# A change to a kernel

A Trainium2 kernel in raw Bass. Each change is traced through the code before it is run; then its result is given, and at the end why.

## The inputs

From the reference program:

~~~python
kernel_name = 'mk_perceiver_d2_seqx_r4_0a54f1'
~~~

The reference program's inputs, by name, type and shape:

~~~text
x: float32 [2, 256, 256]
ctx_1024: float32 [2, 4096, 256]
mask_BxS2_bk1: bool [2, 4096]
L0_xattn_Wq: float32 [256, 256]
L0_xattn_Wk: float32 [256, 256]
L0_xattn_Wv: float32 [256, 256]
L0_xattn_Wo: float32 [256, 256]
L0_attn_W_qkv: float32 [256, 768]
L0_attn_u_qkv: float32 [768]
L0_attn_sigma_qkv: float32 [1]
L0_attn_W_proj: float32 [256, 256]
L0_attn_u_proj: float32 [256]
L0_attn_sigma_proj: float32 [1]
L0_ffn_P_w: float32 [64, 256]
L0_ffn_U1: float32 [12, 64]
L0_ffn_U2: float32 [12, 64]
L0_ffn_U3: float32 [12, 64]
L0_ffn_W1: float32 [12, 256, 256]
L0_ffn_W2: float32 [12, 256, 256]
L0_ffn_b2: float32 [12, 256]
L1_xattn_Wq: float32 [256, 1024]
L1_xattn_bq: float32 [1024]
L1_xattn_Wk: float32 [256, 1024]
L1_xattn_bk: float32 [1024]
L1_xattn_Wv: float32 [256, 1024]
L1_xattn_bv: float32 [1024]
L1_xattn_Wo: float32 [1024, 256]
L1_xattn_bo: float32 [256]
L1_xattn_ln_gamma: float32 [256]
L1_xattn_ln_beta: float32 [256]
L1_attn_Wq: float32 [256, 256]
L1_attn_Wk: float32 [256, 256]
L1_attn_Wv: float32 [256, 256]
L1_attn_Wo: float32 [256, 256]
L1_ffn_w_gate: float32 [768, 256]
L1_ffn_w_up: float32 [768, 256]
L1_ffn_w_down: float32 [256, 768]
~~~

## The kernel

This version passes the check below. Parts that the changes do not touch are left out, as marked.

~~~python
import concourse.bass as bass
from concourse import mybir
from contextlib import ExitStack
F32 = mybir.dt.float32
F16 = mybir.dt.float16
BF16 = mybir.dt.bfloat16
U8 = mybir.dt.uint8
ALU = mybir.AluOpType
ACT = mybir.ActivationFunctionType
AX = mybir.AxisListType
P = 128
B = 2
SQ = 256
NT = B * SQ // P
TOK = B * SQ
D = 256
KT = D // P
SK = 4096
NH = 16
CH = 512
NCH = B * SK // CH
def hold(eng, sem, value, passed):
    eng.wait_ge(sem, value)
    eng.sem_inc(passed, 1)
class Chip:
    def __init__(self, nc, ctx):
# ... lines 27 to 29 left out
        self.s_ps = [self.s_all[:, 0:1024], self.s_all[:, 1024:2048]]
        self.s_banks = [self.s_all[:, i * 512:(i + 1) * 512] for i in range(4)]
        self.a_ps = [self.psum("a0", 512), self.psum("a1", 512)]
        self.o_ps = [self.psum("o0", 512), self.psum("o1", 512)]
# ... lines 34 to 38 left out
        self.ident = self.sb("ident", [P, P], F32)
        self.ones = self.sb("ones", [P, P], F32)
        self.half = self.sb("half", [P, 8], F32)
    def psum(self, name, cols):
        return self.ctx.enter_context(self.nc.psum_tensor(name, [P, cols], F32))
    def sb(self, name, shape, dt, scope=None):
        return (scope or self.ctx).enter_context(self.nc.sbuf_tensor(name, shape, dt))
    def sem(self, name):
        self.sems.append(self.sem_scope.enter_context(self.nc.semaphore(name)))
        return self.sems[-1]
# ... lines 49 to 52 left out
            def _(pool):
                for s in sems[0::4]:
                    pool.sem_clear(s)
            @block.vector
            def _(dve):
                for s in sems[1::4]:
                    dve.sem_clear(s)
            @block.scalar
            def _(act):
                for s in sems[2::4]:
                    act.sem_clear(s)
            @block.tensor
            def _(pe):
                for s in sems[3::4]:
                    pe.sem_clear(s)
        self.sem_scope.close()
def load_constants(chip, x_dram, query_weight, context):
    nc = chip.nc
    loaded, made = chip.sem("x_loaded"), chip.sem("const_made")
    with nc.Block() as block:
        @block.sync
        def _(sp):
            sp.dma_start(chip.x[:], x_dram.rearrange("(t p) d -> p t d", p=P)).then_inc(loaded, 16)
            query_weight.loads(sp)
            context.first_loads(sp)
            sp.wait_ge(loaded, 16)
        @block.gpsimd
        def _(pool):
            pool.memset(chip.ones[:], 1.0).then_inc(made, 1)
            pool.memset(chip.half[:], -0.5).then_inc(made, 1)
            pool.memset(chip.ident[:], 0.0).then_inc(made, 1)
            pool.wait_ge(made, 3)
            pool.affine_select(out=chip.ident[:], in_=chip.ident[:], compare_op=ALU.not_equal, fill=1.0,
                               base=0, pattern=[[-1, P]], channel_multiplier=1).then_inc(made, 1)
def layer_norm(chip, tag, after=()):
# ... lines 88 to 97 left out
            def _(sp):
                for p in after:
                    p.loads(sp)
# ... lines 101 to 116 left out
            def _(pool):
                pool.wait_ge(var, 1)
                pool.tensor_tensor(rs[:], ve[:], chip.half[:, 0:NT], ALU.pow).then_inc(rstd, 1)
            @block.tensor
            def _(pe):
                pe.wait_ge(xn_done, NT)
                for k in range(KT):
                    for t in range(NT):
                        last = pe.transpose(chip.a_ps[k][:, t * P:(t + 1) * P],
                                            chip.xn[:, t, k * P:(k + 1) * P], chip.ident[:])
                    last.then_inc(tr, 1)
            @block.scalar
            def _(act):
                act.wait_ge(tr, 2)
                act.activation(chip.xnT[:, 1, :], chip.a_ps[1][:], ACT.Copy).then_inc(tr_out, 1)
class Prefetch:
    def __init__(self, chip, tag, scope, dram):
        self.src = dram.rearrange("(k p) n -> p k n", p=P)
        self.w = chip.sb(f"{tag}_pw", list(self.src.shape), F32, scope)
        self.loaded = chip.sem(f"{tag}_pld")
    def loads(self, sp):
        sp.dma_start(self.w[:], self.src).then_inc(self.loaded, 16)
    def work(self, pool):
        pass
class Context:
    def __init__(self, chip, scope, ctxT, weights, bias_k):
        self.weights, self.bias_k = weights, bias_k
        self.wf = [chip.sb(f"wf{i}", [P, KT, NH * hd], F32, scope) for i, hd in enumerate((16, 16, 64, 64))]
        self.bk = chip.sb("bk", [P, NH * 64 // P], F32, scope)
        self.cf = [chip.sb(f"cf{j}", [P, KT, CH], F32, scope) for j in range(2)]
        self.ctx_v = ctxT.rearrange("(k p) t -> p k t", p=P)
        self.bk_loaded = chip.sem("bk_loaded")
        self.w_loaded, self.c_loaded = [chip.sem(f"w_loaded{i}") for i in range(4)], [chip.sem(f"c_loaded{j}") for j in range(2)]
# ... lines 150 to 156 left out
def project_context(chip, context, mask, mask_out, scratch, beside):
# ... lines 158 to 162 left out
    VW = [min(512, d) for d in dims]
# ... lines 164 to 167 left out
    NTILE = len(tiles)
    NB = 4
    assert 2 * NTILE % NB == 0
    OUTS = 6
    PAIRS = NCH // 2
    with ExitStack() as scope:
# ... lines 174 to 187 left out
        c_hi, c_lo, passed = chip.sem("c_hi"), chip.sem("c_lo"), chip.sem("c_passed")
# ... lines 189 to 192 left out
        def halves(j, n):
            l, kind, m, s = tiles[n]
            bank = chip.banks[(j * NTILE + n) % NB]
            if kind == "k":
                return bank, kst[l][0][j][:, m, :], kst[l][1][j][:, m, :]
            hd, nh = hds[l], VW[l] // hds[l]
# ... lines 199 to 201 left out
        with nc.Block() as block:
            @block.sync
            def _(sp):
# ... lines 205 to 207 left out
                def step(it, j, last):
# ... lines 209 to 214 left out
                    for l in range(2):
# ... lines 216 to 219 left out
                        vd = scratch[l][1].rearrange("h p c e -> p h c e")
# ... lines 221 to 233 left out
            def _(pool):
                for l in range(2):
                    for j in range(2):
                        pool.memset(vst[l][j][:, :, :, 0:1], 1.0).then_inc(stage_free[j], 8)
                for side in beside:
                    side.work(pool)
            @block.tensor
            def _(pe):
                with pe.Fori(0, PAIRS) as it:
                    for j in range(2):
                        pe.wait_ge(c_lo, it * 2 + (j + 1))
                        for n, (l, kind, m, s) in enumerate(tiles):
# ... lines 246 to 248 left out
                            bank = chip.banks[(j * NTILE + n) % NB]
# ... lines 250 to 266 left out
            def _(act):
# ... lines 268 to 274 left out
                def step(it, j, last):
                    act.wait_ge(stage_free[j], it * (OUTS * 16) + 16)
                    for n, (l, kind, m, s) in enumerate(tiles):
# ... lines 278 to 284 left out
                        else:
                            act.activation(hi, src, ACT.Copy).then_inc(hi_done, 1)
# ... lines 287 to 292 left out
            def _(dve):
                dve.memset(chip.half[:, 7:8], -0.5).then_inc(lo_done, NB)
                for i in range(4):
                    dve.wait_ge(w_hi, i + 1)
                    dve.tensor_tensor(wl[i][:], wf[i][:], wh[i][:], ALU.subtract).then_inc(w_lo, 1)
                    if i == 1:
                        dve.wait_ge(c_hi, 1)
                        dve.tensor_tensor(clo[0][:], cf[0][:], chi[0][:], ALU.subtract).then_inc(c_lo, 1)
                dve.wait_ge(mask_in, 16)
                dve.tensor_scalar(m16[:], m8[:], 60000.0, -60000.0, ALU.mult, ALU.add).then_inc(mask_made, 1)
                def step(it, j, last):
                    for n, (l, kind, m, s) in enumerate(tiles):
                        if n == NTILE // 2 and not last:
                            dve.wait_ge(c_hi, it * 2 + (j + 2))
                            dve.tensor_tensor(clo[1 - j][:], cf[1 - j][:], chi[1 - j][:], ALU.subtract).then_inc(c_lo, 1)
                        dve.wait_ge(hi_done, tile_no(it, j, n + 1))
                        src, hi, lo = halves(j, n)
                        if l == 1 and kind == "k":
                            dve.scalar_tensor_tensor(out=lo, in0=src, scalar=bk[:, m:m + 1], in1=hi,
                                                     op0=ALU.add, op1=ALU.subtract).then_inc(lo_done, 1)
                        else:
                            dve.tensor_tensor(lo, src, hi, ALU.subtract).then_inc(lo_done, 1)
# ... lines 315 to 319 left out
def project_queries(chip, tag, weight, bias_q, hd, q_dram, early=None):
    nc = chip.nc
    MT = NH * hd // P
    with ExitStack() as scope:
# ... lines 324 to 327 left out
        loaded, ready, hi, lo, out = (chip.sem(f"{tag}_{n}") for n in ("ld", "rdy", "hi", "lo", "out"))
        with nc.Block() as block:
            @block.sync
            def _(sp):
                if bias_q is not None:
                    sp.dma_start(bq[:], bias_q).then_inc(loaded, 16)
                if early is not None:
                    early(sp)
                qd = q_dram.rearrange("h (m p) t -> h p m t", p=P)
                sp.wait_ge(hi, MT)
                sp.dma_start(qd[0], qh[:]).then_inc(out, 16)
                sp.wait_ge(lo, MT)
                sp.dma_start(qd[1], ql[:]).then_inc(out, 16)
                sp.wait_ge(out, 32)
            @block.tensor
            def _(pe):
                pe.wait_ge(weight.loaded, 16)
                for m in range(MT):
                    if m >= 4:
                        pe.wait_ge(lo, m - 3)
                    for k in range(KT):
                        last = pe.matmul(chip.banks[m % 4], w[:, k, m * P:(m + 1) * P], chip.xnT[:, k, :],
                                         start=(k == 0), stop=(k == KT - 1))
                    last.then_inc(ready, 1)
            @block.scalar
            def _(act):
                for m in range(MT):
                    act.wait_ge(ready, m + 1)
                    if bias_q is None:
                        act.activation(qh[:, m, :], chip.banks[m % 4], ACT.Copy).then_inc(hi, 1)
                    else:
                        if m == 0:
                            act.wait_ge(loaded, 16)
                        act.activation(qh[:, m, :], chip.banks[m % 4], ACT.Identity, bias=bq[:, m:m + 1]).then_inc(hi, 1)
            @block.vector
            def _(dve):
                for m in range(MT):
                    dve.wait_ge(hi, m + 1)
                    if bias_q is None:
                        dve.tensor_tensor(ql[:, m, :], chip.banks[m % 4], qh[:, m, :], ALU.subtract).then_inc(lo, 1)
                    else:
                        dve.scalar_tensor_tensor(out=ql[:, m, :], in0=chip.banks[m % 4], scalar=bq[:, m:m + 1],
                                                 in1=qh[:, m, :], op0=ALU.add, op1=ALU.subtract).then_inc(lo, 1)
class CrossBuffers:
    def __init__(self, chip, tag, hd, scope, q_dram, k_dram, v_dram):
        self.hd, self.q_dram, self.k_dram, self.v_dram = hd, q_dram, k_dram, v_dram
# ... lines 374 to 377 left out
        else:
            self.k1 = [chip.sb(f"{tag}_k1{w}", [P, SK], F16, scope) for w in range(4)]
            self.k2 = [chip.sb(f"{tag}_k2{w}", [KR, SK], F16, scope) for w in range(4)]
            self.q1 = [chip.sb(f"{tag}_q1{w}", [P, SQ], F16, scope) for w in range(4)]
        self.qa = [chip.sb(f"{tag}_qa{w}", [KR, SQ], F16, scope) for w in range(4)]
        self.qb = [chip.sb(f"{tag}_qb{w}", [KR, SQ], F16, scope) for w in range(4)]
        self.v = [chip.sb(f"{tag}_v{w}", [P, SK // P, 1 + 2 * hd], F16, scope) for w in range(4)]
        self.loaded = [chip.sem(f"{tag}_ld{w}") for w in range(4)]
        self.rows_in = [chip.sem(f"{tag}_rows{w}") for w in range(4)]
    def load_keys_values(self, eng, it, w):
        b, j, hd = w // 2, w % 2, self.hd
        keys, head = slice(b * SK, (b + 1) * SK), bass.ds(it * (2 * hd) + j * hd, hd)
        if hd == 16:
            places = ((self.k1[w], 0, 0), (self.k1[w], 16, 1), (self.k1[w], 32, 0))
        else:
            places = ((self.k1[w], 0, 0), (self.k1[w], 64, 1), (self.k2[w], 0, 0))
        for buf, at, half in places:
            eng.dma_start(buf[at:at + hd, :], self.k_dram[half, head, keys]).then_inc(self.loaded[w], 16)
        vd = self.v_dram[bass.ds(it * 2 + j, 1), :, b * (SK // P):(b + 1) * (SK // P), :]
        eng.dma_start(self.v[w][:], vd.rearrange("h p c e -> p (h c) e")).then_inc(self.loaded[w], 16)
    def load_queries(self, eng, it, w):
        b, j, hd = w // 2, w % 2, self.hd
        toks, head = slice(b * SQ, (b + 1) * SQ), bass.ds(it * (2 * hd) + j * hd, hd)
        if hd == 16:
            places = ((self.qa[w], 0, 0), (self.qa[w], 16, 0), (self.qa[w], 32, 1))
        else:
# ... lines 404 to 409 stand in the diff
    small = hd == 16
    GR = 8
    GK = SK // P // GR
    NA = 2 * SK // 512
    AI = NA + 1
    VC = 1 + 2 * hd
    NP = 8
    VL = 3
    W = 4
    PAIRS = NH // 2
    KR = 64 if small else 66
    MC = 49 if small else 64
    POOL_GROUPS = (1, 2, 4, 5, 6, 7) if small else (1, 2, 4, 5, 7)
    VECTOR_GROUPS = tuple(g for g in range(GR) if g not in POOL_GROUPS)
    with ExitStack() as scope:
        qa, qb, v, loaded, rows_in = buffers.qa, buffers.qb, buffers.v, buffers.loaded, buffers.rows_in
        if small:
            kbuf = buffers.k1
        else:
            k1, k2, q1 = buffers.k1, buffers.k2, buffers.q1
        prob = [chip.sb(f"{tag}_p{i}", [P, GK, SQ], F32, scope) for i in range(NP)]
        rest = [chip.sb(f"{tag}_r{i}", [P, GK, SQ], F16, scope) for i in range(NP)]
        mx = [chip.sb(f"{tag}_mx{i}", [P, 2, NA // 2], F32, scope) for i in range(2)]
        nm = [chip.sb(f"{tag}_nm{i}", [P, 2], F32, scope) for i in range(2)]
        nmh = [chip.sb(f"{tag}_nmh{i}", [P, 2], F16, scope) for i in range(2)]
        mcol = [chip.sb(f"{tag}_mcol{i}", [P, 2, P], F32, scope) for i in range(2)]
        rd = [chip.sb(f"{tag}_rd{i}", [P, 2], F32, scope) for i in range(2)]
        ov = [chip.sb(f"{tag}_ov{i}", [P, 2, hd], F32, scope) for i in range(2)]
        preset = [chip.sem(f"{tag}_preset{w}") for w in range(W)]
        s_ready, p_ready = chip.sem(f"{tag}_s"), chip.sem(f"{tag}_p")
        a_ready, a_done = chip.sem(f"{tag}_a"), chip.sem(f"{tag}_ad")
        rest_dve, rest_pool = chip.sem(f"{tag}_rv"), chip.sem(f"{tag}_rp")
        pv_done, o_step, m_step = chip.sem(f"{tag}_pv"), chip.sem(f"{tag}_o"), chip.sem(f"{tag}_m")
        NLOAD = 7
        PRESETS = 3 if small else 1
        ROWS = 48 if small else 16
        cleared, passed = chip.sem(f"{tag}_cleared"), chip.sem(f"{tag}_passed")
        SP_, PP_, AP_, OP_ = 2, NP, 2, 8
        NPOOL = len(POOL_GROUPS)
        def k_pass2(w, c):
            ks = slice(c * P, (c + 1) * P)
# ... lines 451 to 453 left out
        def k_pass1(w, qt, c):
            qs, ks = slice(qt * P, (qt + 1) * P), slice(c * 512, (c + 1) * 512)
# ... lines 456 to 462 left out
        def ahead(it, w, n):
            w += n
            if w >= W:
                w, it = w - W, it + 1
                if isinstance(it, int) and it >= PAIRS:
                    return None
            return it, w
# ... lines 470 to 498 left out
        def all_units(eng, body, first):
            first()
            body(0, 0)
            with eng.Fori(0, PAIRS - 1) as it:
                for w in range(1, W):
                    body(it, w)
                body(it + 1, 0)
            for w in range(1, W):
                body(PAIRS - 1, w)
        with nc.Block() as block:
            @block.sync
            def _(sp):
                for w in range(W):
                    sp.wait_ge(preset[w], PRESETS)
                    if small:
                        sp.dma_start(kbuf[w][48:49, :], mask_rows[w // 2:w // 2 + 1, :]).then_inc(rows_in[w], 16)
                        sp.dma_start(kbuf[w][49:51, :], key_rows).then_inc(rows_in[w], 16)
# ... lines 516 to 523 left out
                sp.wait_ge(pv_done, group_no(PAIRS - 1, W - 1, GR) + PP_)
            @block.tensor
            def _(pe):
                def scores(it, w, g, half):
# ... lines 528 to 552 left out
                def values(it, w, g, half):
# ... lines 554 to 584 left out
                def unit(it, w):
                    for g in range(GR):
                        u = (it, w) if g + 2 < GR else ahead(it, w, 1)
                        work = a_work(it, w, g)
# ... lines 589 to 633 left out
            def _(dve):
# ... lines 635 to 652 left out
                def output(it, w):
# ... lines 654 to 683 left out
                def unit(it, w):
                    for g in range(GR):
                        u = (it, w) if g + 1 < GR else ahead(it, w, 1)
                        work = a_work(it, w, g)
# ... lines 688 to 699 left out
def rows_project(chip, tag, src, dims, weight, finish, bias_in=None, after=()):
# ... lines 701 to 710 left out
            def _(sp):
                if bias_in is not None:
                    sp.dma_start(bi[:], bias_in).then_inc(bias_ld, 16)
                    weight.loads(sp)
                    sp.wait_ge(bias_ld, 16)
                for p in after:
                    p.loads(sp)
            @block.gpsimd
            def _(pool):
                for p in after:
                    p.work(pool)
# ... lines 722 to 737 left out
            def _(act):
                for k in range(K):
                    act.wait_ge(tr, k + 1)
                    if bias_in is None:
                        act.activation(srcT[:, k, :], tbank[k % 2][:], ACT.Copy).then_inc(tr_out, 1)
                    else:
                        if k == 0:
                            act.wait_ge(bias_ld, 16)
                        act.activation(srcT[:, k, :], tbank[k % 2][:], ACT.Identity, bias=bi[:, k:k + 1]).then_inc(tr_out, 1)
            @block.vector
            def _(dve):
                for t in range(NT):
                    dve.wait_ge(ready, t + 1)
                    finish(dve, t, done)
                dve.wait_ge(done, NT)
# ... lines 753 to 756 left out
class NormRows:
    def __init__(self, chip, scope, bo, gamma, beta):
        self.chip, self.src = chip, (bo, gamma, beta)
        self.rows = [chip.sb(f"nr_row{i}", [P, D], F32, scope) for i in range(3)]
        self.residual = chip.sb("nr_residual", [P, NT, D], F32, scope)
        self.shifted = chip.sb("nr_shifted", [P, NT, D], F32, scope)
        self.loaded, self.made = chip.sem("nr_ld"), chip.sem("nr_made")
    def wide(self, i):
        return self.rows[i][:].unsqueeze(1).to_broadcast([P, NT, D])
    def loads(self, sp):
        for r, d in zip(self.rows, self.src):
            sp.dma_start(r[:], d.partition_broadcast(P)).then_inc(self.loaded, 16)
    def work(self, pool):
# ... lines 770 to 782 left out
            def _(pool):
                pool.wait_ge(var, 1)
                pool.tensor_tensor(rs[:], ve[:], chip.half[:, 0:NT], ALU.pow).then_inc(rstd, 1)
# ... lines 786 to 805 left out
        self.chip, self.n, self.out = chip, n, out
# ... lines 807 to 813 left out
        self.loaded, self.step = chip.sem(f"{tag}_ld"), chip.sem(f"{tag}_step")
    def loads(self, sp):
        sp.dma_start(self.w[:], self.w_dram.rearrange("(k p) n -> p k n", p=P)).then_inc(self.loaded, 16)
        sp.dma_start(self.u[:], self.u_dram.partition_broadcast(P)).then_inc(self.loaded, 16)
        sp.dma_start(self.prm[:], self.sp_dram.partition_broadcast(P)).then_inc(self.loaded, 16)
# ... lines 819 to 826 left out
        def folded(t, width):
            while width > 1:
                h = width // 2
                link(pool.tensor_tensor(t[:, 0:h], t[:, 0:h], t[:, h:2 * h], ALU.add))
                if width % 2:
                    link(pool.tensor_tensor(t[:, 0:1], t[:, 0:1], t[:, 2 * h:width], ALU.add))
                width = h
# ... lines 834 to 853 left out
def self_attention(chip, tag, weights, select, att, beside, scale=None, mask=None, centre=None, scales=None):
# ... lines 855 to 873 left out
        nm = [chip.sb(f"{tag}_nm{i}", [P, 4], F32, scope) for i in range(4)]
# ... lines 875 to 901 left out
            def _(sp):
                sp.dma_start(sel[:], select.rearrange("c p m -> p c m")).then_inc(ld, 16)
                if mask is not None:
                    sp.dma_start(mk[:], mask).then_inc(ld, 16)
                if centre is not None:
                    sp.dma_start(cm[:], centre.rearrange("c p m -> p c m")).then_inc(ld, 16)
                for side in beside:
                    side.loads(sp)
                sp.wait_ge(ld, NLD)
            @block.gpsimd
            def _(pool):
                for side in beside:
                    side.work(pool)
# ... lines 915 to 1129 left out
class ExpertWeights:
    def __init__(self, chip, scope, w1T, w2T, pT, uT, b2, tri):
        L, DA = 12, 64
# ... lines 1133 to 1143 left out
        self.loaded, self.split = chip.sem("ew_ld"), chip.sem("ew_split")
    def loads(self, sp):
        for i in range(2):
            sp.dma_start(self.ws[i][:], self.src[i].rearrange("(k p) n -> p k n", p=P)).then_inc(self.loaded, 16)
        for place, source in self.router:
            sp.dma_start(place, source).then_inc(self.router_loaded, 16)
# ... lines 1150 to 1153 left out
    def work(self, pool):
        pool.wait_ge(self.loaded, 32)
        self.halve(pool, 0)
def experts(chip, tag, weights):
    nc = chip.nc
    L, DA = 12, 64
    NC3 = NT * 3
    with ExitStack() as scope:
# ... lines 1162 to 1177 left out
        PAIRS = L // 2
# ... lines 1179 to 1182 left out
            def _(pool):
                weights.halve(pool, 1)
# ... lines 1185 to 1303 left out
class DequantisedWeights:
    def __init__(self, chip, tag, scope, mats, outs):
# ... lines 1306 to 1311 left out
        self.loaded, self.step, self.scaled = (chip.sem(f"{tag}_{n}") for n in ("ld", "step", "scaled"))
# ... lines 1313 to 1324 left out
    def loads(self, sp):
        for i in range(3):
            sp.dma_start(self.flat(i), self.mats[i].rearrange("(o p) c -> p o c", p=P)).then_inc(self.loaded, 16)
# ... lines 1328 to 1335 left out
    def work(self, pool):
# ... lines 1337 to 1342 left out
        NBK = self.NBK
        for i in range(3):
            w, s, r = self.w[i], self.s[i], self.r[i]
            wide = lambda a: a[:].unsqueeze(2).to_broadcast([P, NBK, 32])
# ... lines 1347 to 1351 left out
def quantised_ffn(chip, tag, dequantised, upT, gateT, downT, out_dram):
    nc = chip.nc
    I6 = 6
    QM = 32767.0
    with ExitStack() as scope:
# ... lines 1357 to 1369 left out
        with nc.Block() as block:
            @block.vector
            def _(dve):
# ... lines 1373 to 1378 left out
                def scale(i, factor=1.0 / QM):
# ... lines 1380 to 1385 left out
                def qdq(i, t, src):
                    scale(i)
                    rounded(t, src, rc[:, i:i + 1])
                    dve.tensor_scalar(t, t, MAGIC, sc[:, i:i + 1], ALU.subtract, ALU.mult).then_inc(qd, 1)
                def chunk_maxima(first):
                    for n in range(first, first + I6):
                        dve.wait_ge(ev, n + 1)
                        dve.tensor_reduce(cm[:, n:n + 1], (gate if n < I6 else up)[:, n % I6, :], AX.X, ALU.max, apply_absolute_value=True).then_inc(cmd, 1)
                    dve.wait_ge(cmd, first + I6)
                    i = 1 + first // I6
                    dve.tensor_reduce(am[:, i:i + 1], cm[:, first:first + I6], AX.X, ALU.max).then_inc(amd, 1)
                dve.memset(magic[:], MAGIC).then_inc(magic_set, 1)
                dve.tensor_reduce(am[:, 0:1], chip.xnT[:], AX.XY, ALU.max, apply_absolute_value=True).then_inc(amd, 1)
# ... lines 1399 to 1407 left out
                dve.tensor_reduce(am[:, 3:4], gate[:], AX.XY, ALU.max, apply_absolute_value=True).then_inc(amd, 1)
# ... lines 1409 to 1412 left out
                dve.tensor_reduce(am[:, 4:5], gate[:], AX.XY, ALU.max, apply_absolute_value=True).then_inc(amd, 1)
# ... lines 1414 to 1418 left out
                dve.tensor_scalar(gate[:], gate[:], MAGIC, sc[:, 4:5], ALU.subtract, ALU.mult).then_inc(qd, 1)
                for t in range(NT):
                    dve.wait_ge(dn, t + 1)
                    dve.tensor_tensor(chip.x[:, t, :], chip.banks[t][:, 0:D], chip.x[:, t, :], ALU.add).then_inc(out, 1)
            @block.gpsimd
            def _(pool):
                for i in range(5):
                    pool.wait_ge(amd, i + 1)
                    pool.partition_all_reduce(ar[:, i:i + 1], am[:, i:i + 1], P, bass.bass_isa.ReduceOp.absmax).then_inc(ard, 1)
# ... lines 1428 to 1455 left out
            def _(act):
                for n, (_i, dst, srcs) in enumerate(jobs):
                    act.wait_ge(tr, n + 1)
                    act.activation(dst, chip.banks[4 + n % 4][:, 0:len(srcs) * P], ACT.Copy).then_inc(tro, 1)
                for n in range(2 * I6):
                    act.wait_ge(mm, n + 1)
                    act.activation((gate if n < I6 else up)[:, n % I6, :], chip.banks[n % 4], ACT.Copy).then_inc(ev, 1)
# ... lines 1463 to 1466 left out
                act.activation(sg[:], sg[:], ACT.Identity, bias=magic[:], scale=65536.0).then_inc(sgd, 1)
            @block.sync
            def _(sp):
                ov = out_dram.rearrange("(t p) d -> p t d", p=P)
                for t in range(NT):
                    sp.wait_ge(out, t + 1)
                    sp.dma_start(ov[:, t, :], chip.x[:, t, :]).then_inc(stored, 16)
                sp.wait_ge(stored, 16 * NT)
def perceiver(nc, t, out):
    with ExitStack() as ctx:
        chip = Chip(nc, ctx)
        scratch = [(nc.dram_tensor(f"keys{l}", [2, NH * hd, B * SK], F16).ap(),
                    nc.dram_tensor(f"values{l}", [NH, P, B * SK // P, 1 + 2 * hd], F16).ap())
                   for l, hd in enumerate((16, 64))]
        queries = [nc.dram_tensor(f"queries{l}", [2, NH * hd, TOK], F16).ap() for l, hd in enumerate((16, 64))]
        mask_out = nc.dram_tensor("mask_rows", [B, SK], F16).ap()
        sc = chip.sb("sn", [P, 2], F32)
        with ExitStack() as scope:
            spectral = [SpectralScale(chip, "sq", scope, t["s0w"], 3 * D, t["s0u"], t["s0s"], sc[:, 0:1]),
                        SpectralScale(chip, "sp", scope, t["s0p"], D, t["s0pu"], t["s0ps"], sc[:, 1:2])]
            context = Context(chip, scope, t["ctxT"], [(t["a0k"], t["a0v"]), (t["a1k"], t["a1v"])], t["a1bk"])
            with ExitStack() as inner:
                wq = Prefetch(chip, "q0", inner, t["a0q"])
                load_constants(chip, t["x"], wq, context)
                layer_norm(chip, "ln0")
                project_queries(chip, "q0", wq, None, 16, queries[0])
            project_context(chip, context, t["mask"], mask_out, scratch, spectral)
        with ExitStack() as block0:
            wo = Prefetch(chip, "o0", block0, t["a0o"])
            weights = [Prefetch(chip, f"s0{n}", block0, t[f"s0{n}"]) for n in "qkv"]
# ... lines 1497 to 1504 stand in the diff
                expert_weights = ExpertWeights(chip, scope, t["f0w1"], t["f0w2"], t["f0p"], t["f0u"], t["f0b"], t["tri"])
                att = chip.sb("att1", [P, NT, D], F32, scope)
                wo = Prefetch(chip, "o1", scope, t["s0p"])
                self_attention(chip, "s0", weights, t["select"], att, [expert_weights, wo], scale=sc[:, 0:1], mask=t["causal"])
                def finish(dve, n, done):
                    dve.scalar_tensor_tensor(out=chip.x[:, n, :], in0=chip.banks[n][:, 0:D], scalar=sc[:, 1:2],
                                             in1=chip.x[:, n, :], op0=ALU.mult, op1=ALU.add).then_inc(done, 1)
                rows_project(chip, "o1", att, D, wo, finish)
                layer_norm(chip, "ln2")
                experts(chip, "moe", expert_weights)
        chip.recycle_semaphores()
        with ExitStack() as scope:
            acc = chip.sb("acc1", [P, NT, D], F32, scope)
            att = chip.sb("att2", [P, NT, NH * 64], F32, scope)
            with ExitStack() as inner:
                buffers = CrossBuffers(chip, "x1", 64, inner, queries[1], *scratch[1])
                def early(sp):
                    for w in range(4):
                        sp.dma_start(buffers.k2[w][64:66, :], t["ones2"]).then_inc(buffers.rows_in[w], 16)
                        buffers.load_keys_values(sp, 0, w)
                with ExitStack() as innermost:
                    wq = Prefetch(chip, "q1", innermost, t["a1q"])
                    layer_norm(chip, "ln3", after=[wq])
                    project_queries(chip, "q1", wq, t["a1bq"], 64, queries[1], early)
                cross_attention(chip, "x1", buffers, att)
            wo = Prefetch(chip, "o2", scope, t["a1o"])
            rows = NormRows(chip, scope, t["a1bo"], t["a1g"], t["a1b"])
            def finish(dve, n, done):
                if n == 0:
                    dve.wait_ge(rows.made, 2)
                dve.tensor_tensor(acc[:, n, :], chip.banks[n][:, 0:D], rows.residual[:, n, :], ALU.add).then_inc(done, 1)
            rows_project(chip, "o2", att, NH * 64, wo, finish, bias_in=t["a1bv"], after=[rows])
            normed_output(chip, "no", acc, rows)
        with ExitStack() as scope:
            weights = [Prefetch(chip, f"s1{n}", scope, t[f"s1{n}"]) for n in "qkv"]
            wo = Prefetch(chip, "o3", scope, t["s1o"])
# ... lines 1541 to 1545 left out
            with ExitStack() as inner:
                att = chip.sb("att3", [P, NT, D], F32, inner)
# ... lines 1548 to 1551 left out
def kernel(**inputs):
    import numpy as np
    import concourse.bacc as bacc
    from concourse.bass_utils import run_bass_kernel_spmd
    def a(name):
        return np.asarray(inputs[name])
    def columns(name):
        return a(name).reshape(-1, P).T
    def pad_heads(w):
        out = np.zeros((w.shape[0], NH, 32), w.dtype)
        out[:, :, :16] = w.reshape(w.shape[0], NH, 16)
        return out.reshape(w.shape[0], NH * 32)
    centre = np.zeros((2, P, P), np.float32)
    for h in range(4):
        s = slice(32 * h, 32 * h + 16)
        centre[0, s, s] = np.eye(16) - 1 / 16
        centre[1, s, 32 * h + 16] = 1 / 15
    select = np.zeros((2, 2, 2, P, P), np.float16)
    for kind, halves in enumerate(((0, 0, 1), (0, 1, 0))):
        for at, half in enumerate(halves):
            for pair in range(2):
                for h in range(2):
                    i = 32 * (2 * pair + h)
# ... lines 1575 to 1587 stand in the diff
        "s0pu": a("L0_attn_u_proj"), "s0ps": a("L0_attn_sigma_proj"),
        "causal": np.triu(np.full((P, P), -1e30, np.float32), 1), "select": select,
        "f0p": a("L0_ffn_P_w").T, "f0u": np.concatenate([a("L0_ffn_U1"), a("L0_ffn_U2"), a("L0_ffn_U3")]).T,
        "f0w1": a("L0_ffn_W1").transpose(2, 0, 1).reshape(D, 12 * D),
        "f0w2": a("L0_ffn_W2").transpose(2, 0, 1).reshape(D, 12 * D), "f0b": a("L0_ffn_b2"),
        "tri": np.tril(np.ones((12, 12), np.float32), -1),
        "a1q": a("L1_xattn_Wq"), "a1bq": columns("L1_xattn_bq"), "a1k": a("L1_xattn_Wk"), "a1bk": columns("L1_xattn_bk"),
        "a1v": a("L1_xattn_Wv"), "a1bv": columns("L1_xattn_bv"), "a1o": a("L1_xattn_Wo"), "a1bo": a("L1_xattn_bo"),
        "a1g": a("L1_xattn_ln_gamma"), "a1b": a("L1_xattn_ln_beta"),
        "s1q": pad_heads(a("L1_attn_Wq")), "s1k": pad_heads(a("L1_attn_Wk")), "s1v": a("L1_attn_Wv"),
        "s1o": a("L1_attn_Wo"), "centre": centre,
        "f1g": a("L1_ffn_w_gate"), "f1u": a("L1_ffn_w_up"), "f1d": a("L1_ffn_w_down"),
    }
    nc = bacc.Bacc("TRN2", target_bir_lowering=False, num_devices=1)
    arrays, t = {}, {}
    for name, value in host.items():
        value = np.ascontiguousarray(value)
        arrays[f"in_{name}"] = value
        t[name] = nc.dram_tensor(f"in_{name}", value.shape, mybir.dt.from_np(value.dtype), kind="ExternalInput").ap()
    out = nc.dram_tensor("out_0", (TOK, D), F32, kind="ExternalOutput").ap()
    perceiver(nc, t, out)
    r = run_bass_kernel_spmd(nc, [arrays], core_ids=[0])
    return r.results[0]["out_0"].reshape(B, SQ, D)
~~~

## The check

Each version is built for the chip and then run in the instruction-level simulator with its race detector on. The run must end, and the outputs must be finite and agree with the reference within bounds. A version can fail by a data race, a semaphore race, a deadlock, NaN or inf, wrong values, a read of memory that it has not written, or a refusal by the build. The simulator fills memory that was never written with NaN and refuses most reads of bytes that still belong to an earlier tile. The race detector takes semaphore waits and drains, with what follows from them, as order. Queue order serves between TensorE's matmuls and transposes, except in the row-tile case below; on another engine it does not order a compute instruction's write after an earlier compute instruction's read, whatever the distance. It also counts as data races, when nothing orders them, two engines on one PSUM bank and 32-partition quadrant, reads included; two matmuls from different row tiles of one tiling mode into one bank and quadrant; and two Pool instructions in which different Q7 cores both read or both write the same 16 partitions, the cores being counted from each operand's start partition. A wait on an engine's compute instruction covers its earlier compute instructions. Most reads of SBUF or PSUM bytes last written under another tensor's name are refused, padding included.

## Change 1, to the kernel above

~~~diff
--- before.py
+++ after.py
@@ -404,6 +404,300 @@
             places = ((self.q1[w], 0, 0), (self.q1[w], 64, 0), (self.qa[w], 0, 1))
         for buf, at, half in places:
             eng.dma_start(buf[at:at + hd, :], self.q_dram[half, head, toks]).then_inc(self.loaded[w], 16)
+class SmallCrossBuffers:
+    def __init__(self, chip, tag, scope, q_dram, k_dram, v_dram):
+        self.q_dram, self.k_dram, self.v_dram = q_dram, k_dram, v_dram
+        self.k = [chip.sb(f"{tag}_k{w}", [P, SK // 2], F16, scope) for w in range(4)]
+        self.qa = [chip.sb(f"{tag}_qa{w}", [P, SQ], F16, scope) for w in range(4)]
+        self.qb = [chip.sb(f"{tag}_qb{w}", [P, SQ], F16, scope) for w in range(4)]
+        self.v = [chip.sb(f"{tag}_v{w}", [P, SK // P, 33], F16, scope) for w in range(4)]
+        self.vf = [chip.sb(f"{tag}_vf{w}", [P, SK // P, 32], F32, scope) for w in range(4)]
+        self.loaded = [chip.sem(f"{tag}_ld{w}") for w in range(4)]
+        self.rows_in = [chip.sem(f"{tag}_rows{w}") for w in range(4)]
+    def load_rows(self, eng, w, mask_rows, key_rows, q_rows):
+        b, half = w // 2, SK // 2
+        for h in range(2):
+            ks = slice(h * half, (h + 1) * half)
+            eng.dma_start(self.k[w][64 * h + 48:64 * h + 49, :], mask_rows[b:b + 1, ks]).then_inc(self.rows_in[w], 16)
+            eng.dma_start(self.k[w][64 * h + 49:64 * h + 51, :], key_rows[:, ks]).then_inc(self.rows_in[w], 16)
+            eng.dma_start(self.qa[w][64 * h + 48:64 * h + 64, :], q_rows).then_inc(self.rows_in[w], 16)
+    def load(self, eng, it, w):
+        b, j, half = w // 2, w % 2, SK // 2
+        head = bass.ds(it * 32 + j * 16, 16)
+        for h in range(2):
+            ks = slice(b * SK + h * half, b * SK + (h + 1) * half)
+            for at, part in ((0, 0), (16, 1), (32, 0)):
+                eng.dma_start(self.k[w][64 * h + at:64 * h + at + 16, :], self.k_dram[part, head, ks]).then_inc(self.loaded[w], 16)
+            toks = slice(b * SQ, (b + 1) * SQ)
+            for at, part in ((0, 0), (16, 0), (32, 1)):
+                eng.dma_start(self.qa[w][64 * h + at:64 * h + at + 16, :], self.q_dram[part, head, toks]).then_inc(self.loaded[w], 16)
+        vd = self.v_dram[bass.ds(it * 2 + j, 1), :, b * (SK // P):(b + 1) * (SK // P), :]
+        eng.dma_start(self.v[w][:], vd.rearrange("h p c e -> p (h c) e")).then_inc(self.loaded[w], 16)
+def cross_attention_small(chip, tag, buffers, att, mask_rows, key_rows, q_rows, fold, after=()):
+    nc = chip.nc
+    GR, GK, W, VL, NP = 8, 4, 4, 3, 8
+    PAIRS = NH // 2
+    UNITS = PAIRS * W
+    hd = 16
+    NLOAD, ROWS, PRESETS = 13, 6, 2
+    USES = 18
+    abank = [chip.a_ps[0], chip.a_ps[1], chip.o_ps[0]]
+    o = chip.o_ps[1]
+    with ExitStack() as scope:
+        kbuf, qa, qb, v, vf, loaded, rows_in = (buffers.k, buffers.qa, buffers.qb, buffers.v, buffers.vf,
+                                                buffers.loaded, buffers.rows_in)
+        prob = [chip.sb(f"{tag}_p{i}", [P, GK, SQ], F32, scope) for i in range(NP)]
+        mx = [chip.sb(f"{tag}_mx{i}", [P, 2, GR], F32, scope) for i in range(2)]
+        nm = [chip.sb(f"{tag}_nm{i}", [P, 2], F32, scope) for i in range(2)]
+        mcol = [chip.sb(f"{tag}_mcol{i}", [P, 2, 2, 64], F16, scope) for i in range(2)]
+        ident = chip.sb(f"{tag}_ident", [P, P], F16, scope)
+        fold_sb = chip.sb(f"{tag}_fold", [P, 32], F32, scope)
+        o_sb = chip.sb(f"{tag}_osb", [P, SQ], F32, scope)
+        zero = chip.sb(f"{tag}_zero", [P, 2, 2], F32, scope)
+        rd = [chip.sb(f"{tag}_rd{i}", [P, 2], F32, scope) for i in range(2)]
+        preset = [chip.sem(f"{tag}_preset{w}") for w in range(W)]
+        s_ready, p_ready, pv_done = chip.sem(f"{tag}_s"), chip.sem(f"{tag}_p"), chip.sem(f"{tag}_pv")
+        chunk_ready, chunk_done = chip.sem(f"{tag}_c"), chip.sem(f"{tag}_cd")
+        nm_done, mcol_done = chip.sem(f"{tag}_nm"), chip.sem(f"{tag}_mc")
+        qb_ready, qb_done = chip.sem(f"{tag}_qr"), chip.sem(f"{tag}_qd")
+        o_copied, x_ready, x_done, rd_done = (chip.sem(f"{tag}_{n}") for n in ("oc", "xr", "xd", "rdd"))
+        vf_done, ones_set, fold_in = chip.sem(f"{tag}_vf"), chip.sem(f"{tag}_ones"), chip.sem(f"{tag}_fold")
+        cleared, ident_made, passed = chip.sem(f"{tag}_cl"), chip.sem(f"{tag}_id"), chip.sem(f"{tag}_ps")
+        def nth(u, per, plus):
+            return u[0] * (W * per) + (u[1] * per + plus)
+        def ahead(u, n):
+            it, w = u[0], u[1] + n
+            while w >= W:
+                it, w = it + 1, w - W
+            while w < 0:
+                it, w = it - 1, w + W
+            if isinstance(it, int) and not 0 <= it < PAIRS:
+                return None
+            return it, w
+        def body_work(u, g):
+            place = [2 * g, 2 * g + 1, 2 * g + 2][0 if g < 4 else 1 if g < 6 else 2]
+            pair = (ahead(u, 1), 6 + g) if g < 2 else (ahead(u, 2), g - 2)
+            work = [(place + h, "c", pair[0], 2 * pair[1] + h) for h in range(2)]
+            if g == 4:
+                work.insert(0, (8, "t", ahead(u, 1), 0))
+            if g == 5:
+                work.append((13, "x", ahead(u, -1), 0))
+            return [a for a in work if a[2] is not None]
+        def bank(place):
+            return abank[place % 3]
+        def chunks_before(u, place):
+            return nth(u, 16, 28 + (place if place < 8 else place - 1 if place < 13 else place - 2))
+        def wait_free(eng, u, place):
+            p, b = place - 3, u
+            while True:
+                if p < 0:
+                    p, b = p + USES, (b[0], b[1] - 1)
+                if isinstance(b[0], int) and b[0] * W + b[1] < -2:
+                    return
+                kinds = {at: kind for g in range(GR) for at, kind, _a, _n in body_work(b, g)}
+                if p in kinds:
+                    break
+                p -= 3
+            if kinds[p] == "t":
+                eng.wait_ge(qb_done, nth(b, 1, 2))
+            elif kinds[p] == "x":
+                eng.wait_ge(x_done, nth(b, 1, 0))
+            else:
+                eng.wait_ge(chunk_done, chunks_before(b, p) + 1)
+        def all_units(eng, body):
+            body((0, -2))
+            body((0, -1))
+            body((0, 0))
+            with eng.Fori(0, PAIRS - 1) as it:
+                for w in range(1, W):
+                    body((it, w))
+                body((it + 1, 0))
+            for w in range(1, W):
+                body((PAIRS - 1, w))
+        def real(u):
+            return not (isinstance(u[0], int) and u[0] * W + u[1] < 0)
+        def is_first(u):
+            return isinstance(u[0], int) and u[0] * W + u[1] == 0
+        with nc.Block() as block:
+            @block.sync
+            def _(sp):
+                for w in range(W):
+                    sp.wait_ge(preset[w], PRESETS)
+                    buffers.load_rows(sp, w, mask_rows, key_rows, q_rows)
+                    buffers.load(sp, 0, w)
+                sp.dma_start(fold_sb[:], fold).then_inc(fold_in, 16)
+                for p in after:
+                    p.loads(sp)
+                with sp.Fori(0, PAIRS - 1) as it:
+                    for w in range(W):
+                        hold(sp, pv_done, nth((it, w), GR, GR), passed)
+                        buffers.load(sp, it + 1, w)
+                sp.wait_ge(pv_done, UNITS * GR)
+            @block.tensor
+            def _(pe):
+                def scores(u, g):
+                    w = u[1]
+                    if g == 0:
+                        pe.wait_ge(qb_done, nth(u, 1, 1))
+                    if not (is_first(u) and g < 2):
+                        pe.wait_ge(p_ready, nth(u, GR, g - 1))
+                    for j in range(2):
+                        for h in range(2):
+                            r, c = slice(64 * h, 64 * h + 64), 2 * h + j
+                            last = pe.matmul(chip.s_ps[g % 2][:, c * SQ:(c + 1) * SQ], kbuf[w][r, (2 * g + j) * P:(2 * g + j + 1) * P],
+                                             qb[w][r, :], start=True, stop=True)
+                    last.then_inc(s_ready, 1)
+                def chunk(u, place, a, n):
+                    w, qt, c, h = a[1], n // 8, n // 2 % 4, n % 2
+                    if n == 0:
+                        pe.wait_ge(preset[w], PRESETS)
+                        pe.wait_ge(rows_in[w], 16 * ROWS)
+                        pe.wait_ge(loaded[w], a[0] * (16 * NLOAD) + 16 * NLOAD)
+                    r = slice(64 * h, 64 * h + 64)
+                    pe.matmul(bank(place)[:], qa[w][r, qt * P:(qt + 1) * P], kbuf[w][r, c * 512:(c + 1) * 512],
+                              start=True, stop=True).then_inc(chunk_ready, 1)
+                def negated_maxima(u, place, a):
+                    pe.wait_ge(mcol_done, nth(a, 2, 2))
+                    out, i = bank(place), a[1] % 2
+                    pe.matmul(out[:, 0:SQ], ident[:], qa[a[1]][:], start=True, stop=False, skip_group_check=True)
+                    for qt in range(2):
+                        last = pe.matmul(out[:, qt * P:(qt + 1) * P], mcol[i][:, qt].rearrange("p a c -> p (a c)"), ident[:],
+                                         start=False, stop=(qt == 1), skip_group_check=True)
+                    last.then_inc(qb_ready, 1)
+                def folded(u, place, a):
+                    pe.wait_ge(o_copied, nth(a, 1, 1))
+                    for qt in range(2):
+                        last = pe.matmul(bank(place)[:, qt * 32:qt * 32 + 32], o_sb[:, qt * P:(qt + 1) * P], fold_sb[:],
+                                         start=True, stop=True)
+                    last.then_inc(x_ready, 1)
+                def values(u, g):
+                    w = u[1]
+                    if g == 0:
+                        if not is_first(u):
+                            pe.wait_ge(o_copied, nth(u, 1, 0))
+                        pe.wait_ge(vf_done, nth(u, 1, 1))
+                    pe.wait_ge(p_ready, nth(u, GR, g + 1))
+                    for c in range(GK):
+                        kt = 16 * (c // 2) + 2 * g + c % 2
+                        last = pe.matmul(o[32 * c:32 * c + 32, 0:SQ], vf[w][:, kt, :], prob[g % NP][:, c, :],
+                                         start=(g == 0), stop=(g == GR - 1), skip_group_check=True)
+                    last.then_inc(pv_done, 1)
+                def body(u):
+                    for g in range(GR):
+                        if real(u) or (u[1] == -1 and g >= 6):
+                            s = u if g + 2 < GR else ahead(u, 1)
+                            if s:
+                                scores(s, (g + 2) % GR)
+                        for place, kind, a, n in body_work(u, g):
+                            wait_free(pe, u, place)
+                            if kind == "c":
+                                chunk(u, place, a, n)
+                            elif kind == "t":
+                                negated_maxima(u, place, a)
+                            else:
+                                folded(u, place, a)
+                        if real(u):
+                            if g >= VL:
+                                values(u, g - VL)
+                            elif not is_first(u):
+                                values((u[0], u[1] - 1) if u[1] else (u[0] - 1, W - 1), GR + g - VL)
+                pe.wait_ge(ident_made, 1)
+                pe.wait_ge(fold_in, 16)
+                all_units(pe, body)
+                for g in range(GR - VL, GR):
+                    values((PAIRS - 1, W - 1), g)
+                folded(None, 13, (PAIRS - 1, W - 1))
+            @block.scalar
+            def _(act):
+                def queries(a, place):
+                    act.wait_ge(qb_ready, nth(a, 1, 1))
+                    act.activation(qb[a[1]][:], bank(place)[:, 0:SQ], ACT.Copy).then_inc(qb_done, 1)
+                def copied(a):
+                    act.wait_ge(pv_done, nth(a, GR, GR))
+                    act.activation(o_sb[:], o[:, 0:SQ], ACT.Copy).then_inc(o_copied, 1)
+                def body(u):
+                    if not real(u):
+                        if u[1] == -1:
+                            queries((0, 0), 8)
+                        return
+                    for g in range(GR):
+                        act.wait_ge(s_ready, nth(u, GR, g + 1))
+                        if not is_first(u):
+                            act.wait_ge(pv_done, nth(u, GR, g + 1 - NP))
+                        act.activation(prob[g % NP][:], chip.s_ps[g % 2][:].rearrange("p (c q) -> p c q", q=SQ),
+                                       ACT.Exp, scale=hd ** -0.5).then_inc(p_ready, 1)
+                        if g == 4 and ahead(u, -1):
+                            copied(ahead(u, -1))
+                        if g == 5 and ahead(u, 1):
+                            queries(ahead(u, 1), 8)
+                all_units(act, body)
+                copied((PAIRS - 1, W - 1))
+            @block.gpsimd
+            def _(pool):
+                for w in (2, 3):
+                    for t in (kbuf[w], qa[w]):
+                        pool.memset(t[:], 0.0).then_inc(preset[w], 1)
+                for i in range(2):
+                    pool.memset(mcol[i][:], 0.0).then_inc(cleared, 1)
+                pool.memset(zero[:], 0.0).then_inc(cleared, 1)
+                for w in range(W):
+                    pool.memset(vf[w][:, :, hd:32], 1.0).then_inc(ones_set, 1)
+                pool.wait_ge(cleared, 3)
+                pool.wait_ge(ones_set, W)
+                def maximum_columns(a):
+                    i = a[1] % 2
+                    pool.wait_ge(nm_done, nth(a, 1, 1))
+                    if not (isinstance(a[0], int) and a[0] * W + a[1] < 2):
+                        pool.wait_ge(qb_ready, nth(a, 1, -1))
+                    wide = nm[i][:].unsqueeze(2).to_broadcast([P, 2, 2])
+                    pool.tensor_tensor(mcol[i][:, :, :, 49], wide, zero[:], ALU.add).then_inc(mcol_done, 1)
+                    pool.wait_ge(mcol_done, nth(a, 2, 1))
+                    pool.tensor_tensor(mcol[i][:, :, :, 50], wide, mcol[i][:, :, :, 49], ALU.subtract).then_inc(mcol_done, 1)
+                def whole_values(a):
+                    w = a[1]
+                    pool.wait_ge(loaded[w], a[0] * (16 * NLOAD) + 16 * NLOAD)
+                    pool.tensor_tensor(vf[w][:, :, 0:hd], v[w][:, :, 1:1 + hd], v[w][:, :, 1 + hd:33], ALU.add).then_inc(vf_done, 1)
+                def body(u):
+                    if u[1] == -2 or not ahead(u, 1):
+                        return
+                    maximum_columns(ahead(u, 1))
+                    whole_values(ahead(u, 1))
+                all_units(pool, body)
+            @block.vector
+            def _(dve):
+                for w in (0, 1):
+                    for t in (kbuf[w], qa[w]):
+                        dve.memset(t[:], 0.0).then_inc(preset[w], 1)
+                dve.tensor_copy(ident[:], chip.ident[:]).then_inc(ident_made, 1)
+                def chunk_maximum(u, place, a, n):
+                    dve.wait_ge(chunk_ready, chunks_before(u, place) + 1)
+                    dve.tensor_reduce(mx[a[1] % 2][:, n // 8, n % 8:n % 8 + 1], bank(place)[:], AX.X, ALU.max).then_inc(chunk_done, 1)
+                def maximum(u, a):
+                    i = a[1] % 2
+                    dve.wait_ge(chunk_done, chunks_before(u, 3) + 1)
+                    if not (isinstance(a[0], int) and a[0] * W + a[1] < 2):
+                        dve.wait_ge(mcol_done, nth(a, 2, -2))
+                    dve.tensor_reduce(nm[i][:], mx[i][:], AX.X, ALU.max, negate=True).then_inc(nm_done, 1)
+                def output(place, a):
+                    i, b, j = a[1] % 2, a[1] // 2, a[1] % 2
+                    x = bank(place)[:, 0:64].rearrange("p (t e) -> p t e", e=32)
+                    dve.wait_ge(x_ready, nth(a, 1, 1))
+                    dve.reciprocal(rd[i][:], x[:, :, hd]).then_inc(rd_done, 1)
+                    dve.wait_ge(rd_done, nth(a, 1, 1))
+                    out = att[:, 2 * b:2 * b + 2, bass.ds(a[0] * (2 * hd) + j * hd, hd)]
+                    dve.tensor_tensor(out, x[:, :, 0:hd], rd[i][:].unsqueeze(2).to_broadcast([P, 2, hd]), ALU.mult).then_inc(x_done, 1)
+                def body(u):
+                    for g in range(GR):
+                        for place, kind, a, n in body_work(u, g):
+                            if kind == "c":
+                                chunk_maximum(u, place, a, n)
+                                if n == 15:
+                                    maximum(u, a)
+                            elif kind == "x":
+                                output(place, a)
+                all_units(dve, body)
+                output(13, (PAIRS - 1, W - 1))
+                dve.wait_ge(x_done, UNITS)
 def cross_attention(chip, tag, buffers, att, mask_rows=None, key_rows=None, q_rows=None, after=()):
     nc = chip.nc
     hd = buffers.hd
@@ -1497,8 +1791,8 @@
             with ExitStack() as scope:
                 att = chip.sb("att0", [P, NT, D], F32, scope)
                 with ExitStack() as inner:
-                    buffers = CrossBuffers(chip, "x0", 16, inner, queries[0], *scratch[0])
-                    cross_attention(chip, "x0", buffers, att, mask_out, t["ones2"], t["qrows"], after=[wo, *weights])
+                    buffers = SmallCrossBuffers(chip, "x0", inner, queries[0], *scratch[0])
+                    cross_attention_small(chip, "x0", buffers, att, mask_out, t["ones2"], t["qrows"], t["fold"], after=[wo, *weights])
                 rows_project(chip, "o0", att, D, wo, add_to_x(chip))
             layer_norm(chip, "ln1")
             with ExitStack() as scope:
@@ -1575,13 +1869,15 @@
                     o = 64 * h + 17 * at
                     select[kind, half, pair, i:i + 17, o:o + 17] = np.eye(17)
     select = select.reshape(8, P, P)
+    fold = np.zeros((4, 32, 32), np.float32)
+    fold[:, np.arange(17), np.arange(17)] = 1.0
     qrows = np.zeros((16, SQ), np.float16)
     qrows[0] = 32768.0
     qkv = a("L0_attn_W_qkv")
     host = {
         "x": a("x").reshape(TOK, D), "ctxT": a("ctx_1024").reshape(B * SK, D).T,
         "mask": a("mask_BxS2_bk1"),
-        "ones2": np.ones((2, SK), np.float16), "qrows": qrows,
+        "ones2": np.ones((2, SK), np.float16), "qrows": qrows, "fold": fold.reshape(P, 32),
         "a0q": a("L0_xattn_Wq").T, "a0k": a("L0_xattn_Wk").T, "a0v": a("L0_xattn_Wv").T, "a0o": a("L0_xattn_Wo").T,
         "s0w": qkv, "s0q": pad_heads(qkv[:, 0:D]), "s0k": pad_heads(qkv[:, D:2 * D]), "s0v": qkv[:, 2 * D:],
         "s0u": a("L0_attn_u_qkv"), "s0s": a("L0_attn_sigma_qkv"), "s0p": a("L0_attn_W_proj"),
~~~

### Trace

1. Hunks in order.
 - Hunk 1 adds `SmallCrossBuffers` (k, qa, qb, v, vf; semaphores loaded, rows_in) and `cross_attention_small`. The latter uses `abank` = a_ps[0], a_ps[1], o_ps[0], the accumulator `o` = o_ps[1], the s_ps pairs, prob, mx, nm, mcol, ident, o_sb, rd and 31 semaphores.
 - Hunk 2 calls them for "x0".
 - Hunks 3 and 4 build `fold` as [128, 32] and add it to the host inputs.

2. Do load counts match? `load` issues 2·(3+3)+1 = 13 transfers and NLOAD is 13. `load_rows` issues 2·3 = 6 and ROWS is 6. Each w gets two memsets, PRESETS 2. The reload of (it+1, w) follows `hold(sp, pv_done, nth((it, w), GR, GR), passed)`, so all scores, maxima, vf sums and values of the old unit are finished. Rows 51–63 of each half keep the memset zeros.

3. Do the places and chunk counts agree? g=0..3 take places 0–7; g=4 takes t at 8 and chunks 9, 10; g=5 takes chunks 11, 12 and x at 13; g=6, 7 take 14–17. That is 18, and USES is 18, a multiple of 3. Body (0,-2) does 12 chunks at places 4–7, 9–12 and 14–17, and body (0,-1) does 16, so 28 precede body (0,0). `chunks_before((0,-2), 4)` = -32+28+4 = 0, which is right.

4. Do row tiles share a bank? In `scores`, c = 2h+j puts h=0 in columns 0–511 and h=1 in 512–1023, two banks. The two chunks of a pair, h=0 and h=1, take consecutive places, hence different banks, and a later chunk of the other half in the same bank comes after the wait in `wait_free`. Reuse of s_ps waits `p_ready` at g-1, which is the exp of group g-2.

5. Accumulator `o`: four 32-column matmuls write quadrants 0–3, each starting at g==0, so one quadrant's clearing leaves the others. `kt = 16 * (c // 2) + 2 * g + c % 2` matches key h·2048+(2g+j)·128. ACT copies after `pv_done` reaches 8(u+1); values(u+1, 0) waits `o_copied` at u+1. The operands are fp32 on both sides, and all 32 columns of vf are written (0–15 by the add, 16–31 by the memset).

6. Could PE and ACT wait in a circle? values(u,0), issued at g=3, needs copied(u-1), which follows exp(u,4). scores(u,4) was issued at PE's g=2, and the last values of u-1 also at g=2. Place 11 at g=5 needs queries(u+1), after exp(u,5); scores(u,5) went out at g=3. Loads for u+2 need pv_done of u-2, finished in body u-1. Nothing closes a cycle.

7. Numerics: ident·qa plus the transposed mcol adds hi and lo of the negated maximum at rows 49 and 50, where the keys hold ones. Row 48 carries 32768 against the mask row. `fold` sums 17 columns over four quadrants, and column 16 is the denominator. The values agree.

8. DVE and Pool reuse. mx of a+2 is rewritten after chunk_ready of a chunk that PE issued after `mcol_done` of a. nm waits `mcol_done` of a-2. mcol waits `qb_ready` of a-2. rd[i] of u+2 is rewritten after x_ready(u+2), and PE had by then waited x_done for u at place 16 of body u+1. Each has a semaphore chain; queue order is not leaned on.

9. The x use of a bank: place 13, bank 13%3 = 1, a_ps[1]. In a middle body the next user is chunk 16, and `wait_free` finds kinds[13] == "x" and waits x_done at nth(b,1,0) = u, which is the output of u-1. What of the last bodies? In (7,2), ahead(u,2) is None, so places 14–17 vanish. In (7,3) both ahead(u,1) and ahead(u,2) are None and only x at 13 remains, for unit (7,2). There `wait_free` steps back 10, 7, 4, 1, then 16 and 13 of (7,2), and waits x_done >= 30. So unit (7,1)'s output is covered.

10. After `all_units`, PE runs values for groups 5–7 and then `folded(None, 13, (PAIRS - 1, W - 1))`. This writes bank 1, columns 0–63, all partitions. No `wait_free` stands before it. The previous occupant is x of (7,2), also place 13, bank 1, read by DVE in `output(13, (7,2))`: the reciprocal reads columns 16 and 48 and the tensor_tensor reads columns 0–15 and 32–47, with x_done then 31.

11. Does some other chain order that read before the write? The only wait inside `folded` is `o_copied` >= 32. That comes from ACT's `copied((7,3))`, which waits `pv_done` >= 256, from PE. The values wait `p_ready` from ACT and `vf_done` from Pool. ACT's exps wait `s_ready` and `pv_done`. Pool's last work, for (7,3), ran in body (7,2) and of DVE's increments needed only an earlier `nm_done`. After x_ready 31 nothing on PE, ACT or Pool waits on DVE: no chunk, no t. x_done 31 is awaited by nobody but DVE's closing `dve.wait_ge(x_done, UNITS)`. The PE write and the DVE reads of the same PSUM words are therefore unordered, on every schedule. The Trainium skill's PSUM page also treats TensorE writing and VectorE reading one bank and quadrant at the same time as a collision, and says to guard against it with semaphores.

12. Could PE's own order help? It orders PE's two folds against each other, but not DVE's read of the first against the second.

13. Remaining places. Space: k 16 KiB, vf 16 KiB and prob 32 KiB replace larger k1 and rest buffers, so the total shrinks. o_sb is rewritten by copied(u) after pv_done of u, which PE issues after folded(u-1) and its completion, so that read is covered. The final x_ready and x_done counts reach 32, so the run can end.

14. Ranking: one fault was found, the last fold overwriting a_ps[1] with no wait on x_done 31. In simulated time the DVE read likely comes earlier and the numbers would be right, but the race detector orders by waits, and none exists. The forecast is a data race.

Verdict before the run: it fails with a data race (chance of passing: 9 in 100).

### Result

The version failed with a data race.

~~~text
PsumBankConflict: PSUM bank conflict (core 0): PE WRITE(a1) and the earlier DVE READ(a1) both use PSUM bank 5, partitions 0-31, and nothing orders them: the earlier instruction is DVE instruction #1001 and engine PE is only synchronized with DVE instructions through #999.
Prior Instruction I-4083 : DVE TensorTensor wait:S[x0_rdd]>=31 out=[dt.float32@att0_set+736:[[1024, 128], [256, 2], [1, 16]]] in=[dt.float32@a1_set:[[512, 128], [32, 2], [1, 16]], dt.float32@x0_rd0_set:[[2, 128], [1, 2], [0, 16]]] op=AluOpType.mult  update:S[x0_xd]++1
Current Instruction I-3131 :  PE Matmult wait:S[x0_oc]>=32 out=[dt.float32@a1_set:[[512, 128], [1, 32]]] in=[dt.float32@x0_fold_set:[[32, 128], [1, 32]], dt.float32@x0_osb_set:[[256, 128], [1, 128]]] start_tensor_calc=True stop_tensor_calc=True tile_size=(128, 128) tile_position=(0, 0) 
~~~

## Trying a fix

Steps 9 to 11 found it. The DVE `TensorTensor` waiting `x0_rdd` >= 31 is the output of (7, 2); the `Matmult` waiting `x0_oc` >= 32 is the closing fold into `a1`. DVE #1001 lies past #999, so PE must await `x_done` 31.

~~~diff
--- before.py
+++ after.py
@@ -607,4 +607,5 @@
                 for g in range(GR - VL, GR):
                     values((PAIRS - 1, W - 1), g)
+                pe.wait_ge(x_done, UNITS - 1)
                 folded(None, 13, (PAIRS - 1, W - 1))
             @block.scalar
~~~

`UNITS - 1` is 31, the count reached when DVE finishes the output of (7, 2), so both reads of `a1` precede the write. That output needs only `x_ready` 31, which PE raised in body (7, 3), so no circle forms. The 32nd increment needs `x_ready` 32 and thus comes after the new wait. No memory or semaphore is added. The fault stood at the end of the block, so the remaining risk is mainly a later check or the output values. Chance of passing: 93 in 100.

The patched version passed the check.

The pass confirms that one wait is enough for the whole check, output values and running to the end included; the patched version was not run on a chip. The patch cures the fault: `x_done` 31 is raised by DVE's last read of the bank. It gives up only the freedom of the closing fold to start before DVE has finished with (7, 2), and keeps all of the change. The other closing calls, `values`, `copied` and `output`, carry their own waits.

## Why change 1 failed

The Trainium skill's PSUM page decides the case, and the check enforces it: a TensorE write and a VectorE read of one bank and quadrant must be kept apart by a semaphore. If the two overlapped on a chip, the page predicts a collision error and wrong reads. Between them stand several matmul groups and an ACT copy, so whether they would overlap is not known from the run. Before the change this block called the older `cross_attention`, without this closing fold.

The trace in hindsight. The forecast was right. Steps 9 to 11 decided it, naming the pair, the bank, and the missing order after `x_done` 30.

False words:
- Step 1: "Hunks 3 and 4 build `fold`". The diff has three hunks; the third does both.
- Step 2: "Rows 51–63 of each half keep the memset zeros" holds for `k` only. In `qa`, `load_rows` writes rows 48–63 of each half from `q_rows`, whose rows after the first are zero, so the values are the same.
- Step 8: PE "had by then waited x_done for u at place 16 of body u+1". For the last unit, (7,3), that body is (7,2), where place 16 does not exist, as step 9 says; the wait for `x_done` 30 at place 13 of body (7,3) covers `rd[1]` there.
- Step 13: "k 16 KiB, vf 16 KiB and prob 32 KiB replace". `prob` has the same shape in the old function, 32 KiB in both. The old small k1 shape is in left-out lines, so the claimed shrinkage rests partly on them.

The added wait is the whole difference between the failing version and the patched version. The pass therefore settles, as far as the check goes, the doubts about space and the other reuse chains too. Step 14's remark that the numbers would be right without the wait was not tested by a run.

To carry over. When a software-pipelined loop guards each PSUM bank reuse with a helper wait, check that every call after the loop that writes a bank is ordered after the last reader of that bank, by its own wait counted to that reader's increment or by another semaphore chain that covers it.
